# A change to a kernel

A Trainium2 kernel in raw Bass. Each change is traced through the code before it is run; then its result is given, and at the end why.

## The inputs

From the reference program:

~~~python
kernel_name = 'mk_flamingo_gated_d1_seqx_r4_5b3756'
~~~

The reference program's inputs, by name, type and shape:

~~~text
x: float32 [8, 256, 1024]
ctx_4096: float32 [8, 256, 1024]
g_xattn: float32 [1]
g_ffn: float32 [1]
L0_ffn_gate_w: float32 [2752, 1024]
L0_ffn_up_w: float32 [2752, 1024]
L0_ffn_down_w: float32 [1024, 2752]
L0_ffn_gate_w_scale: float32 []
L0_ffn_up_w_scale: float32 []
L0_ffn_down_w_scale: float32 []
L0_ffn_gate_in_scale: float32 []
L0_ffn_up_in_scale: float32 []
L0_ffn_down_in_scale: float32 []
~~~

## The kernel

This version passes the check below.

~~~python
from contextlib import ExitStack
import concourse.bass as bass
from concourse import mybir
P = 128
BATCH, SEQ, DIM, INNER = 8, 256, 1024, 2752
TT = SEQ // P
KD = DIM // P
HALVES = DIM // 512
PAIRS = -(-INNER // 256)
KI = 2 * PAIRS
TAIL = INNER - (PAIRS - 1) * 256
DTAIL = INNER - (KI - 1) * P
FULL = PAIRS - 1
EPS = 1e-5
FP8_MAX = 448.0
MIN_NORMAL = 2.0 ** -6
ROUND = 2.0 ** 20
SCORE_SCALE = float(SEQ) ** -0.5
def gated_xattn_ffn(nc, x, ctx, ctx_t, scalars, gate_main, gate_tail, up_main, up_tail,
                    down_main, down_tail, out):
    f32, bf16, u16 = mybir.dt.float32, mybir.dt.bfloat16, mybir.dt.uint16
    ALU, ACT, AX = mybir.AluOpType, mybir.ActivationFunctionType, mybir.AxisListType
    es = ExitStack()
    with es:
        def sb(name, shape, dt):
            return es.enter_context(nc.sbuf_tensor(name, shape, dt))
        def ps(name):
            return es.enter_context(nc.psum_tensor(name, [P, 512], f32))
        def sem(name):
            return es.enter_context(nc.semaphore(name))
        w_gate = sb("w_gate", [P, PAIRS, KD, 256], bf16)
        w_up = sb("w_up", [P, PAIRS, KD, 256], bf16)
        w_down = sb("w_down", [P, KI, DIM], bf16)
        hq = sb("hq", [P, KI, SEQ], bf16)
        qT = sb("qT", [P, 2, KD, SEQ], bf16)
        xs = [sb(f"x_row{i}", [P, TT, DIM], f32) for i in range(2)]
        ctx_sb = sb("ctx_sb", [P, TT, DIM], f32)
        ctxT = sb("ctxT", [P, KD, SEQ], f32)
        lnT = sb("lnT", [P, KD, SEQ], f32)
        probs = lnT[:, 0:TT, :]
        z = lnT[:, :, :].rearrange("p (s a) n -> p s (a n)", s=2)
        qrow = sb("qrow", [P, 2, DIM], bf16)
        stage = qrow[:, :, :].rearrange("p a n -> p (a n)").bitcast(f32).rearrange("p (s n) -> p s n", s=2)
        zmag = sb("zmag", [P, 2, DIM], bf16)
        act_sb = sb("act_sb", [P, 2, 512], f32)
        hmag = sb("hmag", [P, 2, 512], bf16)
        ident = sb("ident", [P, P], f32)
        ident_b = sb("ident_b", [P, P], bf16)
        sc = sb("sc", [P, 8], f32)
        fac = sb("fac", [P, 8], f32)
        stats = sb("stats", [P, TT, HALVES, 6], f32)
        mv = sb("mv", [P, TT, 2], f32)
        veps = sb("veps", [P, TT], f32)
        rstd = sb("rstd", [P, TT], f32)
        nhalf = sb("nhalf", [P, TT], f32)
        nm = sb("nm", [P, TT], f32)
        rs2 = sb("rs2", [P, 2, TT], f32)
        nm2 = sb("nm2", [P, 2, TT], f32)
        rs2r = sb("rs2r", [P, 2, TT], f32)
        nm2r = sb("nm2r", [P, 2, TT], f32)
        mx = sb("mx", [P, TT], f32)
        nmx = sb("nmx", [P, TT], f32)
        den = sb("den", [P, TT], f32)
        rden = sb("rden", [P, TT], f32)
        ps_gate = [ps("ps_gate0"), ps("ps_gate1")]
        ps_up = [ps("ps_up0"), ps("ps_up1")]
        ps_down = [ps("ps_down0"), ps("ps_down1")]
        ps_misc = [ps("ps_misc0"), ps("ps_misc1")]
        s_scal = sem("scalars_loaded")
        s_x = [[sem(f"x_loaded{i}_{t}") for t in range(TT)] for i in range(2)]
        s_ctx = sem("ctx_loaded")
        s_ctxt = sem("ctxT_loaded")
        s_wgu = [sem(f"gate_up_weights{p}") for p in range(PAIRS)]
        s_wd = [sem(f"down_weights{h}") for h in range(2)]
        s_store = [sem(f"out_stored{t}") for t in range(TT)]
        s_pad = sem("padding_zeroed")
        s_ident = sem("identity_zeroed")
        s_const = sem("constants_ready")
        s_tanh = sem("tanh_ready")
        s_fac = sem("factors_ready")
        s_var = sem("variance_ready")
        s_rstd = sem("rstd_ready")
        s_nm1 = sem("norm1_ready")
        s_staged = sem("ln_staged")
        s_lnx = sem("ln_transposed")
        s_lne = sem("lnT_written")
        s_score = sem("scores_done")
        s_max = sem("max_ready")
        s_exp = sem("exp_done")
        s_prob = sem("probs_ready")
        s_att = sem("attended")
        s_x1 = sem("x1_ready")
        s_nm2 = sem("norm2_ready")
        s_zmag = sem("scaled_z_ready")
        s_z = sem("z_ready")
        s_q = sem("q_ready")
        s_qx = sem("q_transposed")
        s_qe = sem("qT_written")
        s_gate = sem("gate_done")
        s_up = sem("up_done")
        s_silu = sem("silu_done")
        s_h = sem("hidden_made")
        s_hq = sem("hidden_quantised")
        s_down = sem("down_done")
        s_out = sem("out_ready")
        s_dve = sem("dve_chain")
        NG = TT * HALVES
        NJ = 2 * TT
        def first(b):
            return isinstance(b, int) and b == 0
        block = es.enter_context(nc.Block())
        @block.sync
        def _(sp):
            sp.dma_start(sc[:, :], scalars.to_broadcast([P, 8])).then_inc(s_scal, 16)
            def load_x(a, t, odd):
                sp.dma_start(xs[odd][:, t, :], x[bass.ds(a, 1), t * P:(t + 1) * P, :].rearrange("o p n -> p (o n)"))\
                    .then_inc(s_x[odd][t], 16)
            def load_ctxt(a):
                sp.dma_start(ctxT[:, :, :], ctx_t[bass.ds(a, 1), :, :, :].rearrange("o p k n -> p (o k) n"))\
                    .then_inc(s_ctxt, 16)
            def load_ctx(a):
                sp.dma_start(ctx_sb[:, :, :], ctx[bass.ds(a, 1), :, :].rearrange("o (t p) n -> p (o t) n", p=P))\
                    .then_inc(s_ctx, 16)
            def store(b, t, odd):
                sp.wait_ge(s_out, NG * b + HALVES * (t + 1))
                sp.dma_start(out[bass.ds(b, 1), t * P:(t + 1) * P, :].rearrange("o p n -> p (o n)"), xs[odd][:, t, :])\
                    .then_inc(s_store[t], 16)
            def row(b, odd, following):
                if following:
                    sp.wait_ge(s_score, b + 2)
                    load_ctxt(b + 2)
                    sp.wait_ge(s_att, NG * b + 2 * NG)
                    load_ctx(b + 2)
                for t in range(TT):
                    store(b, t, odd)
                    if following:
                        sp.wait_ge(s_store[t], 16 * b + 16)
                        load_x(b + 2, t, odd)
            for t in range(TT):
                load_x(0, t, 0)
            load_ctxt(0)
            load_ctx(0)
            for t in range(TT):
                load_x(1, t, 1)
            sp.wait_ge(s_score, 1)
            load_ctxt(1)
            sp.wait_ge(s_att, NG)
            load_ctx(1)
            with sp.Fori(0, BATCH - 3, 2) as b:
                row(b, 0, True)
                row(b + 1, 1, True)
            row(BATCH - 2, 0, False)
            row(BATCH - 1, 1, False)
            for t in range(TT):
                sp.wait_ge(s_store[t], 16 * BATCH)
        @block.gpsimd
        def _(pool):
            pool.memset(w_gate[:, FULL, :, TAIL:256], 0.0).then_inc(s_pad, 1)
            pool.memset(w_up[:, FULL, :, TAIL:256], 0.0).then_inc(s_pad, 1)
            pool.wait_ge(s_pad, 2)
            pool.memset(w_down[DTAIL:P, KI - 1, :], 0.0).then_inc(s_pad, 1)
            pool.wait_ge(s_pad, 3)
            pool.memset(nhalf[:, :], -0.5).then_inc(s_const, 1)
            pool.memset(ident[:, :], 0.0).then_inc(s_ident, 1)
            pool.memset(ident_b[:, :], 0.0).then_inc(s_ident, 1)
            pool.wait_ge(s_const, 1)
            pool.wait_ge(s_ident, 2)
            for m in (ident, ident_b):
                pool.affine_select(out=m[:, :], in_=m[:, :], compare_op=ALU.not_equal, fill=1.0,
                                   base=0, pattern=[[-1, P]], channel_multiplier=1).then_inc(s_const, 1)
            def inverse_root(n, t0, t1):
                pool.wait_ge(s_var, n + 1)
                pool.tensor_tensor(rstd[:, t0:t1], veps[:, t0:t1], nhalf[:, t0:t1], ALU.pow).then_inc(s_rstd, 1)
            def roots(a):
                for t in range(TT):
                    inverse_root(3 * a + t, t, t + 1)
                inverse_root(3 * a + TT, 0, TT)
            def load_pair(p):
                pool.dma_start(w_gate[:, p, :, :], gate_main[:, p, :, :]).then_inc(s_wgu[p], 16)
                pool.dma_start(w_up[:, p, :, :], up_main[:, p, :, :]).then_inc(s_wgu[p], 16)
            load_pair(0)
            load_pair(1)
            for t in range(TT):
                inverse_root(t, t, t + 1)
            for p in range(2, FULL):
                load_pair(p)
            pool.dma_start(w_gate[:, FULL, :, 0:TAIL], gate_tail).then_inc(s_wgu[FULL], 16)
            pool.dma_start(w_up[:, FULL, :, 0:TAIL], up_tail).then_inc(s_wgu[FULL], 16)
            inverse_root(TT, 0, TT)
            half = KI // 2
            pool.dma_start(w_down[:, 0:half, :], down_main[:, 0:half, :]).then_inc(s_wd[0], 16)
            pool.dma_start(w_down[:, half:KI - 1, :], down_main[:, half:KI - 1, :]).then_inc(s_wd[1], 16)
            pool.dma_start(w_down[0:DTAIL, KI - 1, :], down_tail).then_inc(s_wd[1], 16)
            with pool.Fori(1, BATCH) as a:
                roots(a)
        @block.scalar
        def _(act):
            act.wait_ge(s_scal, 16)
            act.activation(fac[:, 0:2], sc[:, 0:2], ACT.Tanh).then_inc(s_tanh, 1)
            def ln_stage(a, i, odd):
                t, h = divmod(i, HALVES)
                if h == 0:
                    act.wait_ge(s_nm1, TT * a + t + 1)
                if i >= 2:
                    act.wait_ge(s_lnx, NG * a + i - 1)
                act.activation(stage[:, i % 2, :], xs[odd][:, t, h * 512:(h + 1) * 512], ACT.Identity,
                               bias=nm[:, t:t + 1], scale=rstd[:, t:t + 1]).then_inc(s_staged, 1)
            def ln_evac(a, i):
                t, h = divmod(i, HALVES)
                act.wait_ge(s_lnx, NG * a + i + 1)
                act.activation(lnT[:, 4 * h:4 * h + 4, t * P:(t + 1) * P],
                               ps_misc[i % 2][:, :].rearrange("p (k n) -> p k n", n=P), ACT.Copy)\
                    .then_inc(s_lne, 1)
            def exps(a):
                act.wait_ge(s_max, a + 1)
                for t in range(TT):
                    e = act.activation(probs[:, t, :], ps_misc[0][:, t * SEQ:(t + 1) * SEQ], ACT.Exp,
                                       bias=nmx[:, t:t + 1], scale=SCORE_SCALE, accum_out=den[:, t:t + 1])
                e.then_inc(s_exp, 1)
            def make_z(a, j, odd):
                w, t = divmod(j, TT)
                if j == 0:
                    act.wait_ge(s_nm2, a + 1)
                if j >= 2:
                    act.wait_ge(s_q, NJ * a + j - 1)
                act.activation(zmag[:, j % 2, :], xs[odd][:, t, :], ACT.Identity,
                               bias=nm2r[:, w, t:t + 1], scale=rs2r[:, w, t:t + 1]).then_inc(s_zmag, 1)
                act.activation(z[:, j % 2, :], xs[odd][:, t, :], ACT.Identity,
                               bias=nm2[:, w, t:t + 1], scale=rs2[:, w, t:t + 1]).then_inc(s_z, 1)
            def q_evac(a, j):
                w, t = divmod(j, TT)
                act.wait_ge(s_qx, NJ * a + j + 1)
                act.activation(qT[:, w, :, t * P:(t + 1) * P],
                               ps_misc[(j + 1) % 2][:, :].bitcast(bf16).rearrange("p (k n) -> p k n", n=P), ACT.Copy)\
                    .then_inc(s_qe, 1)
            def silu(b, p):
                act.wait_ge(s_gate, PAIRS * b + p + 1)
                if p >= 2 or not first(b):
                    act.wait_ge(s_hq, PAIRS * b + p - 1)
                act.activation(act_sb[:, p % 2, :], ps_gate[p % 2][:, :], ACT.Silu,
                               scale=fac[:, 2:3]).then_inc(s_silu, 1)
            ln_stage(0, 0, 0)
            ln_stage(0, 1, 0)
            ln_evac(0, 0)
            ln_stage(0, 2, 0)
            ln_evac(0, 1)
            ln_stage(0, 3, 0)
            ln_evac(0, 2)
            ln_evac(0, 3)
            exps(0)
            make_z(0, 0, 0)
            make_z(0, 1, 0)
            make_z(0, 2, 0)
            q_evac(0, 0)
            make_z(0, 3, 0)
            for j in range(1, NJ):
                q_evac(0, j)
            act.wait_ge(s_fac, 1)
            def row(b, odd, following):
                a = b + 1
                for p in range(PAIRS):
                    if following:
                        if p == 1:
                            ln_stage(a, 0, 1 - odd)
                            ln_stage(a, 1, 1 - odd)
                        if p == 2:
                            ln_evac(a, 0)
                            ln_evac(a, 1)
                        if p == 3:
                            ln_stage(a, 2, 1 - odd)
                            ln_stage(a, 3, 1 - odd)
                        if p == 4:
                            ln_evac(a, 2)
                            ln_evac(a, 3)
                        if p == 5:
                            exps(a)
                        if p == 8:
                            make_z(a, 0, 1 - odd)
                        if p == 9:
                            make_z(a, 1, 1 - odd)
                    silu(b, p)
                if following:
                    make_z(a, 2, 1 - odd)
                    q_evac(a, 0)
                    make_z(a, 3, 1 - odd)
                    q_evac(a, 1)
                    q_evac(a, 2)
                    q_evac(a, 3)
            row(0, 0, True)
            with act.Fori(1, BATCH - 2, 2) as b:
                row(b, 1, True)
                row(b + 1, 0, True)
            row(BATCH - 1, 1, False)
        @block.tensor
        def _(pe):
            pe.wait_ge(s_const, 3)
            def ln_transposes(a, i):
                pe.wait_ge(s_staged, NG * a + i + 1)
                if i >= 2:
                    pe.wait_ge(s_lne, NG * a + i - 1)
                elif not first(a):
                    pe.wait_ge(s_qe, NJ * a)
                for k in range(4):
                    m = pe.transpose(ps_misc[i % 2][:, k * P:(k + 1) * P], stage[:, i % 2, k * P:(k + 1) * P],
                                     ident[:, :])
                m.then_inc(s_lnx, 1)
            def scores(a):
                pe.wait_ge(s_lne, NG * a + NG)
                pe.wait_ge(s_ctxt, 16 * a + 16)
                for t in range(TT):
                    for k in range(KD):
                        m = pe.matmul(ps_misc[0][:, t * SEQ:(t + 1) * SEQ], lnT[:, k, t * P:(t + 1) * P],
                                      ctxT[:, k, :], start=(k == 0), stop=(k == KD - 1))
                m.then_inc(s_score, 1)
            def attend(a, g):
                c, h = divmod(g, HALVES)
                if g == 0:
                    pe.wait_ge(s_prob, a + 1)
                    pe.wait_ge(s_ctx, 16 * a + 16)
                if g >= 2:
                    pe.wait_ge(s_x1, NG * a + g - 1)
                for t in range(TT):
                    m = pe.matmul(ps_misc[(g + 1) % 2][:, :], probs[:, t, c * P:(c + 1) * P],
                                  ctx_sb[:, t, h * 512:(h + 1) * 512], start=(t == 0), stop=(t == TT - 1))
                m.then_inc(s_att, 1)
            def q_transposes(a, j):
                pe.wait_ge(s_q, NJ * a + j + 1)
                if j >= 2:
                    pe.wait_ge(s_qe, NJ * a + j - 1)
                else:
                    pe.wait_ge(s_x1, NG * a + NG - 1 + j)
                for k in range(KD):
                    m = pe.transpose(ps_misc[(j + 1) % 2][:, :].bitcast(bf16)[:, k * P:(k + 1) * P],
                                     qrow[:, j % 2, k * P:(k + 1) * P], ident_b[:, :])
                m.then_inc(s_qx, 1)
            def product(b, p, w):
                if p == 0:
                    pe.wait_ge(s_qe, NJ * b + TT * (w + 1))
                if w == 0:
                    pe.wait_ge(s_wgu[p], 32)
                    if p >= 2 or not first(b):
                        pe.wait_ge(s_h, PAIRS * b + p - 1)
                wt, bank, done = ((w_gate, ps_gate, s_gate), (w_up, ps_up, s_up))[w]
                for i in range(2):
                    for k in range(KD):
                        m = pe.matmul(bank[p % 2][:, i * SEQ:(i + 1) * SEQ], wt[:, p, k, i * P:(i + 1) * P],
                                      qT[:, w, k, :], start=(k == 0), stop=(k == KD - 1))
                m.then_inc(done, 1)
            def down(b, g):
                t, h = divmod(g, HALVES)
                if g >= 2 or not first(b):
                    pe.wait_ge(s_out, NG * b + g - 1)
                for k in range(KI):
                    if g == 0 and k % 2 == 0:
                        pe.wait_ge(s_hq, PAIRS * b + k // 2 + 1)
                    if k == 0:
                        pe.wait_ge(s_wd[0], 16)
                    if k == KI // 2:
                        pe.wait_ge(s_wd[1], 32)
                    m = pe.matmul(ps_down[g % 2][:, :], hq[:, k, t * P:(t + 1) * P],
                                  w_down[:, k, h * 512:(h + 1) * 512], start=(k == 0), stop=(k == KI - 1))
                m.then_inc(s_down, 1)
            for i in range(NG):
                ln_transposes(0, i)
            scores(0)
            for g in range(NG):
                attend(0, g)
            for j in range(NJ):
                q_transposes(0, j)
            pe.wait_ge(s_pad, 3)
            def row(b, following):
                a = b + 1
                for p in range(PAIRS):
                    product(b, p, 0)
                    if following:
                        if p == 1:
                            ln_transposes(a, 0)
                            ln_transposes(a, 1)
                        if p == 4:
                            scores(a)
                        if p == 6:
                            attend(a, 2)
                            attend(a, 3)
                    product(b, p, 1)
                    if following:
                        if p == 3:
                            ln_transposes(a, 2)
                            ln_transposes(a, 3)
                        if p == 5:
                            attend(a, 0)
                            attend(a, 1)
                for g in range(NG):
                    down(b, g)
                    if following:
                        if g == 1:
                            q_transposes(a, 0)
                            q_transposes(a, 1)
                        if g == 2:
                            q_transposes(a, 2)
                if following:
                    q_transposes(a, 3)
            row(0, True)
            with pe.Fori(1, BATCH - 1) as b:
                row(b, True)
            row(BATCH - 1, False)
        @block.vector
        def _(dve):
            marks = [0]
            def mark(ins):
                marks[0] += 1
                ins.then_inc(s_dve, 1)
                return marks[0]
            def need(n):
                dve.wait_ge(s_dve, n)
            def fence():
                need(marks[0])
                dve.sem_clear(s_dve)
                marks[0] = 0
            dve.wait_ge(s_scal, 16)
            need(mark(dve.reciprocal(fac[:, 5:8], sc[:, 5:8])))
            dve.scalar_tensor_tensor(out=fac[:, 2:3], in0=sc[:, 2:3], scalar=-1.0, in1=sc[:, 5:6],
                                     op0=ALU.mult, op1=ALU.mult)
            need(mark(dve.scalar_tensor_tensor(out=fac[:, 3:4], in0=sc[:, 3:4], scalar=sc[:, 6:7], in1=fac[:, 7:8],
                                               op0=ALU.mult, op1=ALU.mult)))
            need(mark(dve.tensor_scalar(fac[:, 3:4], fac[:, 3:4], -1.0, None, ALU.mult)))
            dve.wait_ge(s_tanh, 1)
            dve.scalar_tensor_tensor(out=fac[:, 4:5], in0=sc[:, 4:5], scalar=sc[:, 7:8], in1=fac[:, 1:2],
                                     op0=ALU.mult, op1=ALU.mult).then_inc(s_fac, 1)
            dve.wait_ge(s_fac, 1)
            def tile_stats(t, h, odd):
                return mark(dve.bn_stats(stats[:, t, h, :], xs[odd][:, t, h * 512:(h + 1) * 512]))
            def aggregate(t):
                return mark(dve.bn_aggr(mv[:, t, :], stats[:, t, :, :].rearrange("p h s -> p (h s)")))
            def variance(t0, t1):
                dve.tensor_scalar(veps[:, t0:t1], mv[:, t0:t1, 1], EPS, None, ALU.add).then_inc(s_var, 1)
            def ln1_stats(a, t, odd):
                dve.wait_ge(s_x[odd][t], 8 * a + 16 - 8 * odd)
                for h in range(HALVES):
                    n = tile_stats(t, h, odd)
                need(n)
                need(aggregate(t))
                variance(t, t + 1)
            def norm1(a, t):
                dve.wait_ge(s_rstd, 3 * a + t + 1)
                dve.scalar_tensor_tensor(out=nm[:, t:t + 1], in0=mv[:, t:t + 1, 0], scalar=-1.0,
                                         in1=rstd[:, t:t + 1], op0=ALU.mult, op1=ALU.mult).then_inc(s_nm1, 1)
            def norm2(a):
                dve.wait_ge(s_rstd, 3 * a + TT + 1)
                for w in range(2):
                    n = mark(dve.tensor_scalar(rs2[:, w, :], rstd[:, :], fac[:, 5 + w:6 + w], None, ALU.mult))
                need(n)
                for w in range(2):
                    n = mark(dve.scalar_tensor_tensor(out=nm2[:, w, :], in0=mv[:, :, 0], scalar=-1.0,
                                                      in1=rs2[:, w, :], op0=ALU.mult, op1=ALU.mult))
                dve.tensor_scalar(rs2r[:, :, :], rs2[:, :, :], ROUND, None, ALU.mult)
                need(n)
                dve.tensor_scalar(nm2r[:, :, :], nm2[:, :, :], ROUND, None, ALU.mult).then_inc(s_nm2, 1)
            def maxima(a):
                dve.wait_ge(s_score, a + 1)
                need(mark(dve.reduce_max(mx[:, :], ps_misc[0][:, :].rearrange("p (t c) -> p t c", t=TT), AX.X)))
                dve.tensor_scalar(nmx[:, :], mx[:, :], -SCORE_SCALE, None, ALU.mult).then_inc(s_max, 1)
            def normalise(a):
                dve.wait_ge(s_exp, a + 1)
                need(mark(dve.reciprocal(rden[:, :], den[:, :])))
                for t in range(TT):
                    last = dve.tensor_scalar(probs[:, t, :], probs[:, t, :], rden[:, t:t + 1], None, ALU.mult)
                last.then_inc(s_prob, 1)
            def residual1(a, g, odd):
                c, h = divmod(g, HALVES)
                dve.wait_ge(s_att, NG * a + g + 1)
                at = xs[odd][:, c, h * 512:(h + 1) * 512]
                return dve.scalar_tensor_tensor(out=at, in0=ps_misc[(g + 1) % 2][:, :], scalar=fac[:, 0:1], in1=at,
                                                op0=ALU.mult, op1=ALU.add).then_inc(s_x1, 1)
            def attended(a, odd):
                n = [0] * TT
                for t in range(TT):
                    for h in range(HALVES):
                        residual1(a, t * HALVES + h, odd)
                    dve.wait_ge(s_x1, NG * a + HALVES * (t + 1))
                    for h in range(HALVES):
                        n[t] = tile_stats(t, h, odd)
                for t in range(TT):
                    need(n[t])
                    last = aggregate(t)
                need(last)
                variance(0, TT)
            at = {}
            def hidden_product(b, p):
                dve.wait_ge(s_silu, PAIRS * b + p + 1)
                dve.wait_ge(s_up, PAIRS * b + p + 1)
                v = act_sb[:, p % 2, :]
                dve.scalar_tensor_tensor(out=v, in0=ps_up[p % 2][:, :], scalar=fac[:, 3:4], in1=v,
                                         op0=ALU.mult, op1=ALU.mult).then_inc(s_h, 1)
            def hidden_exponent(b, p):
                dve.wait_ge(s_h, PAIRS * b + p + 1)
                high = act_sb[:, p % 2, :].bitcast(u16).rearrange("p (n two) -> p n two", two=2)[:, :, 1]
                at["exponent"] = mark(dve.tensor_scalar(hmag[:, p % 2, :].bitcast(u16), high, 0x7F80, 0x0040,
                                                        ALU.bitwise_and, ALU.bitwise_or))
            def hidden_range(p):
                need(at["exponent"])
                m = hmag[:, p % 2, :]
                at["magnitude"] = mark(dve.tensor_scalar(m, m, 1.5 * MIN_NORMAL, 1.5 * 2.0 ** 8, ALU.max, ALU.min))
            def hidden_add(p):
                need(at["magnitude"])
                v = act_sb[:, p % 2, :]
                at["sum"] = mark(dve.scalar_tensor_tensor(out=v, in0=hmag[:, p % 2, :], scalar=ROUND, in1=v,
                                                          op0=ALU.mult, op1=ALU.add))
            def hq_pair(p):
                return hq[:, 2 * p:2 * p + 2, :].rearrange("p a n -> p (a n)")
            def hidden_subtract(b, p):
                if p == 0 and not first(b):
                    dve.wait_ge(s_down, NG * b)
                need(at["sum"])
                at["rounded"] = mark(dve.scalar_tensor_tensor(out=hq_pair(p), in0=hmag[:, p % 2, :], scalar=-ROUND,
                                                              in1=act_sb[:, p % 2, :], op0=ALU.mult, op1=ALU.add))
            def hidden_clip(p):
                need(at["rounded"])
                dve.tensor_scalar(hq_pair(p), hq_pair(p), FP8_MAX, -FP8_MAX, ALU.min, ALU.max).then_inc(s_hq, 1)
            row_at = {}
            def row_exponent(a, j):
                dve.wait_ge(s_zmag, NJ * a + j + 1)
                m = zmag[:, j % 2, :].bitcast(u16)
                row_at["exponent", j] = mark(dve.tensor_scalar(m, m, 0x7F80, 0x0040, ALU.bitwise_and, ALU.bitwise_or))
            def row_add(a, j):
                dve.wait_ge(s_z, NJ * a + j + 1)
                need(row_at["exponent", j])
                v = z[:, j % 2, :]
                row_at["sum", j] = mark(dve.scalar_tensor_tensor(
                    out=v, in0=zmag[:, j % 2, :], scalar=1.5 * MIN_NORMAL * ROUND, in1=v, op0=ALU.max, op1=ALU.add))
            def row_subtract(a, j):
                if j >= 2:
                    dve.wait_ge(s_qx, NJ * a + j - 1)
                need(row_at["sum", j])
                row_at["rounded", j] = mark(dve.scalar_tensor_tensor(
                    out=qrow[:, j % 2, :], in0=zmag[:, j % 2, :], scalar=1.5 * MIN_NORMAL * ROUND, in1=z[:, j % 2, :],
                    op0=ALU.max, op1=ALU.subtract))
            def row_clip(j):
                need(row_at["rounded", j])
                dve.tensor_scalar(qrow[:, j % 2, :], qrow[:, j % 2, :], FP8_MAX, -FP8_MAX, ALU.min, ALU.max)\
                    .then_inc(s_q, 1)
            def residual2(b, g, odd):
                t, h = divmod(g, HALVES)
                dve.wait_ge(s_down, NG * b + g + 1)
                at = xs[odd][:, t, h * 512:(h + 1) * 512]
                dve.scalar_tensor_tensor(out=at, in0=ps_down[g % 2][:, :], scalar=fac[:, 4:5], in1=at,
                                         op0=ALU.mult, op1=ALU.add).then_inc(s_out, 1)
            for t in range(TT):
                ln1_stats(0, t, 0)
            for t in range(TT):
                norm1(0, t)
            maxima(0)
            normalise(0)
            attended(0, 0)
            norm2(0)
            row_exponent(0, 0)
            row_add(0, 0)
            row_exponent(0, 1)
            row_subtract(0, 0)
            row_add(0, 1)
            row_clip(0)
            row_subtract(0, 1)
            row_exponent(0, 2)
            row_clip(1)
            row_add(0, 2)
            row_exponent(0, 3)
            row_subtract(0, 2)
            row_add(0, 3)
            row_clip(2)
            row_subtract(0, 3)
            row_clip(3)
            def row(b, odd, following):
                fence()
                a = b + 1
                for p in range(PAIRS):
                    if following:
                        if p == 0:
                            ln1_stats(a, 0, 1 - odd)
                            norm1(a, 0)
                        if p == 4:
                            maxima(a)
                        if p == 6:
                            attended(a, 1 - odd)
                    hidden_product(b, p)
                    if p >= 1:
                        hidden_subtract(b, p - 1)
                    hidden_exponent(b, p)
                    if p >= 1:
                        hidden_clip(p - 1)
                    hidden_range(p)
                    if following:
                        if p == 1:
                            ln1_stats(a, 1, 1 - odd)
                        if p == 2:
                            norm1(a, 1)
                        if p == 6:
                            norm2(a)
                        if p == 4:
                            normalise(a)
                        if p == 8:
                            row_exponent(a, 0)
                        if p == 9:
                            row_add(a, 0)
                        if p == 10:
                            row_exponent(a, 1)
                    hidden_add(p)
                    if following and p == 9:
                        row_subtract(a, 0)
                if following:
                    row_clip(0)
                hidden_subtract(b, PAIRS - 1)
                hidden_clip(PAIRS - 1)
                if following:
                    row_add(a, 1)
                    row_subtract(a, 1)
                    row_exponent(a, 2)
                    row_clip(1)
                residual2(b, 0, odd)
                if following:
                    row_add(a, 2)
                    row_exponent(a, 3)
                    row_subtract(a, 2)
                residual2(b, 1, odd)
                if following:
                    row_add(a, 3)
                    row_clip(2)
                    row_subtract(a, 3)
                    row_clip(3)
                residual2(b, 2, odd)
                residual2(b, 3, odd)
            row(0, 0, True)
            with dve.Fori(1, BATCH - 2, 2) as b:
                row(b, 1, True)
                row(b + 1, 0, True)
            row(BATCH - 1, 1, False)
def kernel(x, ctx_4096, g_xattn, g_ffn, L0_ffn_gate_w, L0_ffn_up_w, L0_ffn_down_w, L0_ffn_gate_w_scale,
           L0_ffn_up_w_scale, L0_ffn_down_w_scale, L0_ffn_gate_in_scale, L0_ffn_up_in_scale, L0_ffn_down_in_scale):
    import numpy as np
    import concourse.bacc as bacc
    from concourse.bass_utils import run_bass_kernel_spmd
    def up_pairs(w):
        w = np.asarray(w)
        main = w[:FULL * 256].reshape(FULL, 256, KD, P).transpose(3, 0, 2, 1)
        tail = w[FULL * 256:].reshape(TAIL, KD, P).transpose(2, 1, 0)
        return np.ascontiguousarray(main), np.ascontiguousarray(tail)
    gate_main, gate_tail = up_pairs(L0_ffn_gate_w)
    up_main, up_tail = up_pairs(L0_ffn_up_w)
    down = np.asarray(L0_ffn_down_w)
    down_main = np.ascontiguousarray(down[:, :(KI - 1) * P].reshape(DIM, KI - 1, P).transpose(2, 1, 0))
    down_tail = np.ascontiguousarray(down[:, (KI - 1) * P:].transpose(1, 0))
    ctx = np.ascontiguousarray(np.asarray(ctx_4096))
    ctx_t = np.ascontiguousarray(ctx.reshape(BATCH, SEQ, KD, P).transpose(0, 3, 2, 1))
    scalars = np.concatenate([np.asarray(s).reshape(1, 1) for s in (
        g_xattn, g_ffn, L0_ffn_gate_w_scale, L0_ffn_up_w_scale, L0_ffn_down_w_scale,
        L0_ffn_gate_in_scale, L0_ffn_up_in_scale, L0_ffn_down_in_scale)], axis=1)
    nc = bacc.Bacc("TRN2", target_bir_lowering=False, num_devices=1)
    arrays, args = {}, []
    for name, a in (("x", np.ascontiguousarray(np.asarray(x))), ("ctx", ctx), ("ctx_t", ctx_t), ("scalars", scalars),
                    ("gate_main", gate_main), ("gate_tail", gate_tail), ("up_main", up_main),
                    ("up_tail", up_tail), ("down_main", down_main), ("down_tail", down_tail)):
        arrays[name] = a
        args.append(nc.dram_tensor(name, a.shape, mybir.dt.from_np(a.dtype), kind="ExternalInput").ap())
    args.append(nc.dram_tensor("out", (BATCH, SEQ, DIM), mybir.dt.float32, kind="ExternalOutput").ap())
    gated_xattn_ffn(nc, *args)
    r = run_bass_kernel_spmd(nc, [arrays], core_ids=[0])
    return r.results[0]["out"]
~~~

## The check

Each version is built for the chip and then run in the instruction-level simulator with its race detector on. The run must end, and the outputs must be finite and agree with the reference within bounds. A version can fail by a data race, a semaphore race, a deadlock, NaN or inf, wrong values, a read of memory that it has not written, or a refusal by the build. The simulator fills memory that was never written with NaN and refuses most reads of bytes that still belong to an earlier tile.

## Change 1, to the kernel above

~~~diff
--- before.py
+++ after.py
@@ -54,10 +54,10 @@
         rstd = sb("rstd", [P, TT], f32)
         nhalf = sb("nhalf", [P, TT], f32)
         nm = sb("nm", [P, TT], f32)
-        rs2 = sb("rs2", [P, 2, TT], f32)
-        nm2 = sb("nm2", [P, 2, TT], f32)
-        rs2r = sb("rs2r", [P, 2, TT], f32)
-        nm2r = sb("nm2r", [P, 2, TT], f32)
+        rs2 = sb("rs2", [P, TT, 2], f32)
+        nm2 = sb("nm2", [P, TT, 2], f32)
+        rs2r = sb("rs2r", [P, TT, 2], f32)
+        nm2r = sb("nm2r", [P, TT, 2], f32)
         mx = sb("mx", [P, TT], f32)
         nmx = sb("nmx", [P, TT], f32)
         den = sb("den", [P, TT], f32)
@@ -168,31 +168,30 @@
             for m in (ident, ident_b):
                 pool.affine_select(out=m[:, :], in_=m[:, :], compare_op=ALU.not_equal, fill=1.0,
                                    base=0, pattern=[[-1, P]], channel_multiplier=1).then_inc(s_const, 1)
-            def inverse_root(n, t0, t1):
+            def inverse_root(n, t):
                 pool.wait_ge(s_var, n + 1)
-                pool.tensor_tensor(rstd[:, t0:t1], veps[:, t0:t1], nhalf[:, t0:t1], ALU.pow).then_inc(s_rstd, 1)
-            def roots(a):
-                for t in range(TT):
-                    inverse_root(3 * a + t, t, t + 1)
-                inverse_root(3 * a + TT, 0, TT)
+                pool.tensor_tensor(rstd[:, t:t + 1], veps[:, t:t + 1], nhalf[:, t:t + 1], ALU.pow)\
+                    .then_inc(s_rstd, 1)
             def load_pair(p):
                 pool.dma_start(w_gate[:, p, :, :], gate_main[:, p, :, :]).then_inc(s_wgu[p], 16)
                 pool.dma_start(w_up[:, p, :, :], up_main[:, p, :, :]).then_inc(s_wgu[p], 16)
             load_pair(0)
             load_pair(1)
             for t in range(TT):
-                inverse_root(t, t, t + 1)
+                inverse_root(t, t)
             for p in range(2, FULL):
                 load_pair(p)
             pool.dma_start(w_gate[:, FULL, :, 0:TAIL], gate_tail).then_inc(s_wgu[FULL], 16)
             pool.dma_start(w_up[:, FULL, :, 0:TAIL], up_tail).then_inc(s_wgu[FULL], 16)
-            inverse_root(TT, 0, TT)
+            for t in range(TT):
+                inverse_root(TT + t, t)
             half = KI // 2
             pool.dma_start(w_down[:, 0:half, :], down_main[:, 0:half, :]).then_inc(s_wd[0], 16)
             pool.dma_start(w_down[:, half:KI - 1, :], down_main[:, half:KI - 1, :]).then_inc(s_wd[1], 16)
             pool.dma_start(w_down[0:DTAIL, KI - 1, :], down_tail).then_inc(s_wd[1], 16)
             with pool.Fori(1, BATCH) as a:
-                roots(a)
+                for n in range(2 * TT):
+                    inverse_root(2 * TT * a + n, n % TT)
         @block.scalar
         def _(act):
             act.wait_ge(s_scal, 16)
@@ -219,14 +218,14 @@
                 e.then_inc(s_exp, 1)
             def make_z(a, j, odd):
                 w, t = divmod(j, TT)
-                if j == 0:
-                    act.wait_ge(s_nm2, a + 1)
+                if w == 0:
+                    act.wait_ge(s_nm2, TT * a + t + 1)
                 if j >= 2:
                     act.wait_ge(s_q, NJ * a + j - 1)
                 act.activation(zmag[:, j % 2, :], xs[odd][:, t, :], ACT.Identity,
-                               bias=nm2r[:, w, t:t + 1], scale=rs2r[:, w, t:t + 1]).then_inc(s_zmag, 1)
+                               bias=nm2r[:, t, w:w + 1], scale=rs2r[:, t, w:w + 1]).then_inc(s_zmag, 1)
                 act.activation(z[:, j % 2, :], xs[odd][:, t, :], ACT.Identity,
-                               bias=nm2[:, w, t:t + 1], scale=rs2[:, w, t:t + 1]).then_inc(s_z, 1)
+                               bias=nm2[:, t, w:w + 1], scale=rs2[:, t, w:w + 1]).then_inc(s_z, 1)
             def q_evac(a, j):
                 w, t = divmod(j, TT)
                 act.wait_ge(s_qx, NJ * a + j + 1)
@@ -253,8 +252,7 @@
             make_z(0, 2, 0)
             q_evac(0, 0)
             make_z(0, 3, 0)
-            for j in range(1, NJ):
-                q_evac(0, j)
+            q_evac(0, 1)
             act.wait_ge(s_fac, 1)
             def row(b, odd, following):
                 a = b + 1
@@ -279,10 +277,13 @@
                         if p == 9:
                             make_z(a, 1, 1 - odd)
                     silu(b, p)
+                    if p == 0 and first(b):
+                        q_evac(b, 2)
+                        q_evac(b, 3)
                 if following:
                     make_z(a, 2, 1 - odd)
+                    make_z(a, 3, 1 - odd)
                     q_evac(a, 0)
-                    make_z(a, 3, 1 - odd)
                     q_evac(a, 1)
                     q_evac(a, 2)
                     q_evac(a, 3)
@@ -346,32 +347,36 @@
                         m = pe.matmul(bank[p % 2][:, i * SEQ:(i + 1) * SEQ], wt[:, p, k, i * P:(i + 1) * P],
                                       qT[:, w, k, :], start=(k == 0), stop=(k == KD - 1))
                 m.then_inc(done, 1)
-            def down(b, g):
+            def down(b, g, k0, k1):
                 t, h = divmod(g, HALVES)
-                if g >= 2 or not first(b):
+                if k0 == 0 and (g >= 2 or not first(b)):
                     pe.wait_ge(s_out, NG * b + g - 1)
-                for k in range(KI):
+                for k in range(k0, k1):
                     if g == 0 and k % 2 == 0:
                         pe.wait_ge(s_hq, PAIRS * b + k // 2 + 1)
-                    if k == 0:
+                    if g == 0 and k == 0:
                         pe.wait_ge(s_wd[0], 16)
-                    if k == KI // 2:
+                    if g == 0 and k == KI // 2:
                         pe.wait_ge(s_wd[1], 32)
                     m = pe.matmul(ps_down[g % 2][:, :], hq[:, k, t * P:(t + 1) * P],
                                   w_down[:, k, h * 512:(h + 1) * 512], start=(k == 0), stop=(k == KI - 1))
-                m.then_inc(s_down, 1)
+                if k1 == KI:
+                    m.then_inc(s_down, 1)
             for i in range(NG):
                 ln_transposes(0, i)
             scores(0)
             for g in range(NG):
                 attend(0, g)
-            for j in range(NJ):
-                q_transposes(0, j)
+            q_transposes(0, 0)
+            q_transposes(0, 1)
             pe.wait_ge(s_pad, 3)
             def row(b, following):
                 a = b + 1
                 for p in range(PAIRS):
                     product(b, p, 0)
+                    if p == 0 and first(b):
+                        q_transposes(b, 2)
+                        q_transposes(b, 3)
                     if following:
                         if p == 1:
                             ln_transposes(a, 0)
@@ -389,14 +394,17 @@
                         if p == 5:
                             attend(a, 0)
                             attend(a, 1)
-                for g in range(NG):
-                    down(b, g)
-                    if following:
-                        if g == 1:
-                            q_transposes(a, 0)
-                            q_transposes(a, 1)
-                        if g == 2:
-                            q_transposes(a, 2)
+                down(b, 0, 0, KI - 2)
+                down(b, 1, 0, KI // 2)
+                down(b, 0, KI - 2, KI)
+                down(b, 1, KI // 2, KI)
+                if following:
+                    q_transposes(a, 0)
+                    q_transposes(a, 1)
+                down(b, 2, 0, KI)
+                if following:
+                    q_transposes(a, 2)
+                down(b, 3, 0, KI)
                 if following:
                     q_transposes(a, 3)
             row(0, True)
@@ -431,30 +439,27 @@
                 return mark(dve.bn_stats(stats[:, t, h, :], xs[odd][:, t, h * 512:(h + 1) * 512]))
             def aggregate(t):
                 return mark(dve.bn_aggr(mv[:, t, :], stats[:, t, :, :].rearrange("p h s -> p (h s)")))
-            def variance(t0, t1):
-                dve.tensor_scalar(veps[:, t0:t1], mv[:, t0:t1, 1], EPS, None, ALU.add).then_inc(s_var, 1)
+            def variance(t):
+                dve.tensor_scalar(veps[:, t:t + 1], mv[:, t:t + 1, 1], EPS, None, ALU.add).then_inc(s_var, 1)
             def ln1_stats(a, t, odd):
                 dve.wait_ge(s_x[odd][t], 8 * a + 16 - 8 * odd)
                 for h in range(HALVES):
                     n = tile_stats(t, h, odd)
                 need(n)
                 need(aggregate(t))
-                variance(t, t + 1)
+                variance(t)
             def norm1(a, t):
-                dve.wait_ge(s_rstd, 3 * a + t + 1)
+                dve.wait_ge(s_rstd, 2 * TT * a + t + 1)
                 dve.scalar_tensor_tensor(out=nm[:, t:t + 1], in0=mv[:, t:t + 1, 0], scalar=-1.0,
                                          in1=rstd[:, t:t + 1], op0=ALU.mult, op1=ALU.mult).then_inc(s_nm1, 1)
-            def norm2(a):
-                dve.wait_ge(s_rstd, 3 * a + TT + 1)
-                for w in range(2):
-                    n = mark(dve.tensor_scalar(rs2[:, w, :], rstd[:, :], fac[:, 5 + w:6 + w], None, ALU.mult))
+            def norm2(a, t):
+                dve.wait_ge(s_rstd, 2 * TT * a + TT + t + 1)
+                n = mark(dve.tensor_scalar(rs2[:, t, :], fac[:, 5:7], rstd[:, t:t + 1], None, ALU.mult))
                 need(n)
-                for w in range(2):
-                    n = mark(dve.scalar_tensor_tensor(out=nm2[:, w, :], in0=mv[:, :, 0], scalar=-1.0,
-                                                      in1=rs2[:, w, :], op0=ALU.mult, op1=ALU.mult))
-                dve.tensor_scalar(rs2r[:, :, :], rs2[:, :, :], ROUND, None, ALU.mult)
+                n = mark(dve.tensor_scalar(nm2[:, t, :], rs2[:, t, :], mv[:, t:t + 1, 0], -1.0, ALU.mult, ALU.mult))
+                dve.tensor_scalar(rs2r[:, t, :], rs2[:, t, :], ROUND, None, ALU.mult)
                 need(n)
-                dve.tensor_scalar(nm2r[:, :, :], nm2[:, :, :], ROUND, None, ALU.mult).then_inc(s_nm2, 1)
+                dve.tensor_scalar(nm2r[:, t, :], nm2[:, t, :], ROUND, None, ALU.mult).then_inc(s_nm2, 1)
             def maxima(a):
                 dve.wait_ge(s_score, a + 1)
                 need(mark(dve.reduce_max(mx[:, :], ps_misc[0][:, :].rearrange("p (t c) -> p t c", t=TT), AX.X)))
@@ -471,19 +476,15 @@
                 at = xs[odd][:, c, h * 512:(h + 1) * 512]
                 return dve.scalar_tensor_tensor(out=at, in0=ps_misc[(g + 1) % 2][:, :], scalar=fac[:, 0:1], in1=at,
                                                 op0=ALU.mult, op1=ALU.add).then_inc(s_x1, 1)
-            def attended(a, odd):
-                n = [0] * TT
-                for t in range(TT):
-                    for h in range(HALVES):
-                        residual1(a, t * HALVES + h, odd)
-                    dve.wait_ge(s_x1, NG * a + HALVES * (t + 1))
-                    for h in range(HALVES):
-                        n[t] = tile_stats(t, h, odd)
-                for t in range(TT):
-                    need(n[t])
-                    last = aggregate(t)
-                need(last)
-                variance(0, TT)
+            def attended(a, t, odd):
+                for h in range(HALVES):
+                    residual1(a, t * HALVES + h, odd)
+                dve.wait_ge(s_x1, NG * a + HALVES * (t + 1))
+                for h in range(HALVES):
+                    n = tile_stats(t, h, odd)
+                need(n)
+                need(aggregate(t))
+                variance(t)
             at = {}
             def hidden_product(b, p):
                 dve.wait_ge(s_silu, PAIRS * b + p + 1)
@@ -550,8 +551,10 @@
                 norm1(0, t)
             maxima(0)
             normalise(0)
-            attended(0, 0)
-            norm2(0)
+            attended(0, 0, 0)
+            norm2(0, 0)
+            attended(0, 1, 0)
+            norm2(0, 1)
             row_exponent(0, 0)
             row_add(0, 0)
             row_exponent(0, 1)
@@ -579,8 +582,11 @@
                         if p == 4:
                             maxima(a)
                         if p == 6:
-                            attended(a, 1 - odd)
+                            for t in range(TT):
+                                attended(a, t, 1 - odd)
                     hidden_product(b, p)
+                    if following and p == 2:
+                        norm1(a, 1)
                     if p >= 1:
                         hidden_subtract(b, p - 1)
                     hidden_exponent(b, p)
@@ -590,10 +596,9 @@
                     if following:
                         if p == 1:
                             ln1_stats(a, 1, 1 - odd)
-                        if p == 2:
-                            norm1(a, 1)
                         if p == 6:
-                            norm2(a)
+                            for t in range(TT):
+                                norm2(a, t)
                         if p == 4:
                             normalise(a)
                         if p == 8:
~~~

### Trace

1. The diff, hunk by hunk.
 - `rs2`, `nm2`, `rs2r`, `nm2r` become `[P, TT, 2]`, with the same bytes.
 - Pool: `inverse_root(n, t)` handles one column. There are four `s_rstd` increments a row instead of three.
 - ACT: `make_z` waits `s_nm2 >= TT*a+t+1` when w is 0 and indexes `[:, t, w:w+1]`.
 - ACT prologue: `q_evac(0,2)` and `q_evac(0,3)` move behind `silu(0,0)`. At a row's end `make_z(a,3)` precedes `q_evac(a,0)`.
 - PE: `down` takes a k range, with groups 0 and 1 interleaved over `ps_down0` and `ps_down1`. `q_transposes(0,2)` and `(0,3)` move behind `product(0,0,0)`.
 - DVE: `variance`, `norm2` and `attended` work per t. The prologue runs attended 0, norm2 0, attended 1, norm2 1. `norm1(a,1)` moves earlier in pair 2.

2. Do the counts on `s_var` and `s_rstd` agree? In a row DVE increments `s_var` by `ln1_stats` twice and `attended` twice, four in all. Pool waits for n+1 with n = 4a..4a+3 in the column order 0,1,0,1, which matches. `norm1(a,t)` waits 4a+t+1 and `norm2(a,t)` waits 4a+3+t. For a=0: 1, 2, 3, 4. For a=7: 29, 30, 31, 32. These agree, including the prologue's `inverse_root(TT + t, t)`.

3. Are the new operands of `norm2` legal? `tensor_scalar(rs2[:, t, :], fac[:, 5:7], rstd[:, t:t + 1], ...)` takes a [P,2] input and a [P,1] scalar, all fp32 SBUF from partition 0. `nm2` uses `mv[:, t:t + 1, 0]`, also [P,1], and the immediate -1.0. `rs2` is read after `need(n)`, and `nm2` after the second `need(n)`. Values: `fac[:, 5:7]`·rstd, then -mean·rs2, as before.

4. Does the split `down` keep its order? KI is 22. `down(b,0,0,20)` waits `s_hq` up to 11b+10 and `s_wd[0]`, `s_wd[1]` at k=0 and 11. `down(b,1,0,11)` reads pairs 0..5, already waited for on the same engine. `down(b,0,20,22)` waits 11b+11. Groups 0 and 1 use separate banks, so by the Trainium skill's PSUM page a first matmul's clear in one bank leaves the other's bits alone. Start is at k=0 and stop at k=21. `s_down` rises in the order g=0, then g=1, then 2 and 3, as `residual2` expects.

5. Can the moved prologue transposes hang? PE: `product(0,0,0)` needs `s_qe >= 2`, given by `q_evac(0,0)` and `(0,1)`, which need `s_qx` 1 and 2. Then `q_transposes(0,2)` needs `s_q >= 3` and `s_qe >= 1`, and `(0,3)` needs 4 and 2. ACT passes `silu(0,0)` on `s_gate >= 1`, then evacuates 2 and 3, giving `s_qe` 4 for `product(0,0,1)`. `s_fac` has been raised in DVE's opening. DVE finishes `row_clip(3)` after `s_qx` 1 and 2 only. No cycle appears. `ln_stage(1,0)`, which overwrites the bytes of `qrow`, follows `q_evac(0,3)` on ACT, hence after `s_qx` 4.

6. Does the swap of `make_z(a,3)` and `q_evac(a,0)` hang? `make_z(a,3)` needs `s_q >= 4a+2`, from `row_clip(1)`. `row_clip(1)` follows `row_exponent(a,2)`, which needs `make_z(a,2)`, which needs only `row_clip(0)`. `row_subtract(a,2)` then waits `s_qx` 4a+1 from PE after `down(b,1,...)`, which needs only last row's `s_out`. It proceeds.

7. What did the old wait in `make_z` protect besides `nm2`? The destination is `z[:, j % 2, :]`, and `z = lnT[...].rearrange("p (s a) n -> p s (a n)", s=2)`, so slot 0 is `lnT[:, 0:4, :]`, fp32 elements 0..1023. `probs = lnT[:, 0:TT, :]` is elements 0..511. Slot 0 of `z` therefore covers all of `probs`.

 Reads of `probs`: `attend(a,g)` reads `probs[:, t, c*P:(c+1)*P]`. For g=2 and 3, c is 1, giving elements 128..255 and 384..511.

8. Is `attend(0,2)` or `attend(0,3)` ordered before the write by `make_z(0,0)`? ACT now waits `s_nm2 >= 1`. That value comes from `norm2(0,0)`, which in the prologue precedes `attended(0, 1, 0)`. Behind it: `s_rstd >= 3`, `s_var >= 3`, `attended(0,0,0)`, whose `residual1` calls waited `s_att` 1 and 2. Nothing reached waits for `s_att` 3 or 4.

 On PE, `attend(0,2)` starts after `s_x1 >= 1` and `attend(0,3)` after `s_x1 >= 2`. Neither is waited for by `make_z(0,0)`; its first instruction writes `zmag`, and its second writes `z[:, 0, :]` with no further wait.

 The old wait `s_nm2 >= 1` came after all four `residual1` calls, hence `s_att` 4. In the new form that edge is gone for j=0. `make_z(0,1)` waits `s_nm2 >= 2`, but follows the overlapping write. The pair ACT write of elements 0..1023 against PE reads of 128..255 and 384..511 is unordered.

9. Could another route order it? Earlier ACT waits are `s_max` 1 and `s_lnx`, all before `attend`. `s_q` is tested only for j >= 2. PE waits nothing from ACT after `s_prob`. No route exists.

10. Do later rows share it? There `attended` runs for both t before either `norm2`, so `s_nm2 >= 2a+1` implies `s_att` 4a+4. `make_z(a,0)` is ordered in those rows; the fault lies in row 0 alone.

11. `norm1(a,1)` moved to just after `hidden_product(b,2)` still follows `ln1_stats(a,1)` in pair 1 and waits `s_rstd` 4a+2, clear of any consumer before ACT's pair 3.

12. Weighing: counts, shapes, accumulation and progress hold. The one fault is the lost ordering of `z` slot 0 against `attend(0,2)` and `attend(0,3)` through the alias with `probs`. It is missing on every schedule, and the race detector is expected to report it in the prologue, before any output is compared. A data race is forecast.

Verdict before the run: it fails with a data race (chance of passing: 4 in 100).

### Result

The version failed with a data race.

~~~text
RaceCondition: Single-core race (core 0)
WRITE(lnT) without proper synchronization with prior op READ(lnT) which is PE instruction #39, but this WRITE is only synchronized with PE instructions through #36.
Prior Instruction I-683 :  PE Matmult wait:S[x1_ready]>=2 out=[dt.float32@ps_misc0_set:[[512, 128], [1, 512]]] in=[dt.float32@ctx_sb_set+512:[[2048, 128], [1, 512]], dt.float32@lnT_set+128:[[2048, 128], [1, 128]]] start_tensor_calc=True stop_tensor_calc=False tile_size=(128, 128) tile_position=(0, 0) 
Current Instruction I-267 : ACT Activation out=[dt.float32@lnT_set:[[2048, 128], [1, 1024]]] in=[dt.float32@x_row0_set:[[2048, 128], [1, 1024]], dt.float32@nm2_set:[[4, 128], [1, 1]], dt.float32@rs2_set:[[4, 128], [1, 1]], 0] func=ActivationFunctionType.Identity  update:S[z_ready]++1
~~~

## Trying a fix

Step 8 found it: PE #39, waiting `x1_ready` 2 and reading `lnT_set+128` and `ctx_sb_set+512`, is `attend(0,3)`; I-267 is `make_z(0,0)` writing `z`, synchronized through #36 only. The repair tried here supplies all of `s_att` before that write; waiting there leaves `zmag` early.

~~~diff
--- before.py
+++ after.py
@@ -225,4 +225,6 @@
                 act.activation(zmag[:, j % 2, :], xs[odd][:, t, :], ACT.Identity,
                                bias=nm2r[:, t, w:w + 1], scale=rs2r[:, t, w:w + 1]).then_inc(s_zmag, 1)
+                if j == 0:
+                    act.wait_ge(s_att, NG * a + NG)
                 act.activation(z[:, j % 2, :], xs[odd][:, t, :], ACT.Identity,
                                bias=nm2[:, t, w:w + 1], scale=rs2[:, t, w:w + 1]).then_inc(s_z, 1)
~~~

`s_att` 4 counts every `attend` of row 0, so both readers of `probs` precede the write. PE reaches it through `s_x1` 2, raised before `norm2(0,0)`, so ACT cannot block it. Later `s_att` increments follow the counted ones on PE, and later rows already imply the count. A second fault hidden behind this one, in the moved transposes or split `down`, is the remaining risk; the traced counts make it small. Chance of passing: 90 in 100.

The patched version passed the check.

The run confirms that with the added wait in `make_z` the check finds no race; the patched version was not run on a chip.

The patch cures the fault. It gives up the overlap of row 0's first `z` write with the later `attend` calls; in later rows the wait repeats order already present. Calling `norm2(0, 0)` after `attended(0, 1, 0)` would, by the code, also serve (not run), holding `zmag` back too.

"both readers of `probs`" is too few: all four `attend` calls read it.

## Why change 1 failed

A write through one alias must be ordered after every earlier read of the same bytes through the other; between engines that takes a semaphore path. Before the change one `norm2(0)` behind all four `residual1` calls gave it. The Trainium skill's overview states that engines run independently and unsynchronised access to one memory is a real hazard. A chip could feed PE overwritten probabilities; the DVE and Pool work ahead of `s_nm2` 1 may hide it (inferred, not run).

The trace in hindsight. The cause was right, and steps 7 and 8 decided it. The message confirms `attend(0,3)`; it does not name `attend(0,2)`.

Step 6 is false in "which needs only last row's `s_out`": `down(b,1,...)` also reads every hidden pair, and `down(b,0,20,22)`, ahead of its second part, waits for `s_hq` 11b+11. DVE issues `hidden_clip(PAIRS - 1)` before `row_subtract(a,2)`, so no cycle follows.

Step 9 is false twice. "Earlier ACT waits are `s_max` 1 and `s_lnx`" omits `s_scal` 16 and `s_nm1` 1 and 2. "PE waits nothing from ACT after `s_prob`" overlooks `s_qe` in `q_transposes` and `product`, all after row 0's `attend` calls, so the conclusion holds.

The patched version's pass supports the step 2 to 6 closures in the simulator, though no run tested those hunks alone.

To carry over. When one wait on a combined result is split into per-tile waits, list every buffer the old wait also protected, aliases included, and check that each earlier access to those bytes is still ordered before the first access that conflicts with it, through the smaller count or through another wait.
